# A change to a kernel

A Trainium2 kernel in Tile. Each change is traced through the code before it is run; then its result is given, and at the end why.

## The inputs

From the reference program:

~~~python
kernel_name = 'mk_adj_seq_d1_adj_256_870abe'
def setup_inputs(seed: int = 0):
    np.random.seed(seed)
    _w = jnp.asarray
    def _rec_inputs():
        import jax
        import jax.numpy as jnp
        _gk = jax.random.key(seed)
        x = -9.806e-05 + 1 * jax.random.normal(jax.random.fold_in(_gk, 1), (16, 1024, 256), jnp.float32)
        _a = jax.random.bernoulli(jax.random.fold_in(_gk, 2), 0.00390625, (1024, 1024))
        _a = jnp.logical_or(_a, jnp.swapaxes(_a, -1, -2))
        _a = jnp.logical_or(_a, jnp.eye(1024, dtype=bool))
        _af = _a.astype(jnp.float32)
        _af = _af * jax.random.uniform(jax.random.fold_in(_gk, 3), (1024, 1024), jnp.float32, 0.05, 0.189921)
        adj = _af
        return x, adj
    x, adj = _rec_inputs()
    def _L0_gnn_setup():
        import jax, jax.numpy as jnp
        import numpy as np
        B, C, D = (16, 128, 256)
        key = jax.random.key(seed)
        ks = jax.random.split(key, 12)
        s = 0.05
        return {'h_t': jax.random.normal(ks[0], (B, C, D), jnp.float32), 'A_a': jax.random.normal(ks[1], (C, C), jnp.float32) * s, 'A_m': jax.random.normal(ks[2], (C, C), jnp.float32) * s, 'W1': jax.random.normal(ks[3], (2 * D, D), jnp.float32) * s, 'b1': jax.random.normal(ks[4], (D,), jnp.float32) * s, 'W2': jax.random.normal(ks[5], (D, 1), jnp.float32) * s, 'b2': jax.random.normal(ks[6], (1,), jnp.float32) * s, 'Wa': jax.random.normal(ks[7], (D, D), jnp.float32) * s, 'ba': jax.random.normal(ks[8], (D,), jnp.float32) * s, 'Wm': jax.random.normal(ks[9], (D, D), jnp.float32) * s, 'bm': jax.random.normal(ks[10], (D,), jnp.float32) * s, 'beta1': jnp.float32(1.0), 'beta2': jnp.float32(1.0), 'beta3': jnp.float32(1.0)}
    _L0_gnn_all = _L0_gnn_setup()
    _L0_gnn_in = {k: v for k, v in _L0_gnn_all.items() if k in ('W1', 'b1', 'W2', 'b2', 'Wa', 'ba', 'Wm', 'bm', 'beta1', 'beta2', 'beta3', )}
    del _L0_gnn_all
    return {
        "x": x,
        "adj": adj,
        "L0_gnn_W1": _L0_gnn_in["W1"],
        "L0_gnn_b1": _L0_gnn_in["b1"],
        "L0_gnn_W2": _L0_gnn_in["W2"],
        "L0_gnn_b2": _L0_gnn_in["b2"],
        "L0_gnn_Wa": _L0_gnn_in["Wa"],
        "L0_gnn_ba": _L0_gnn_in["ba"],
        "L0_gnn_Wm": _L0_gnn_in["Wm"],
        "L0_gnn_bm": _L0_gnn_in["bm"],
        "L0_gnn_beta1": _L0_gnn_in["beta1"],
        "L0_gnn_beta2": _L0_gnn_in["beta2"],
        "L0_gnn_beta3": _L0_gnn_in["beta3"],
    }
~~~

## The kernel

This version passes the check below.

~~~python
from contextlib import ExitStack
import concourse.bass as bass
import concourse.tile as tile
from concourse import bass_isa, mybir
from concourse._compat import with_exitstack
from concourse.masks import make_identity
FP = mybir.dt.float32
FR = mybir.dt.float32r
I32 = mybir.dt.int32
AF = mybir.ActivationFunctionType
ALU = mybir.AluOpType
AX = mybir.AxisListType
P = 128
@with_exitstack
def kernel_body(
    ctx: ExitStack,
    tc: tile.TileContext,
    x: bass.AP,
    xT: bass.AP,
    adj: bass.AP,
    adjT: bass.AP,
    W1: bass.AP,
    b1: bass.AP,
    W2: bass.AP,
    b2: bass.AP,
    Wa: bass.AP,
    ba: bass.AP,
    Wm: bass.AP,
    bm: bass.AP,
    beta1: bass.AP,
    beta2: bass.AP,
    beta3: bass.AP,
    out: bass.AP,
):
    nc = tc.nc
    B, N, D = x.shape
    NT = N // P
    DC = D // P
    GB = 4
    NG = B // GB
    GD = GB * D
    W = 64
    NW = P // W
    TW = 5
    E = TW * P
    S = 24
    RC = 5 + S
    BIG = float(N * N)
    assert D == 256 and DC == 2 and NW == 2 and S % 8 == 0
    const = ctx.enter_context(tc.tile_pool(name="const", bufs=1))
    dram = ctx.enter_context(tc.tile_pool(name="dram", bufs=1, space=bass.MemoryType.DRAM))
    table = [dram.tile([N, 2 * GD], FP, name=f"table{g}") for g in range(NG)]
    who = [dram.tile([P, E], FP, name=f"who{w}") for w in range(NT * NW)]
    adj_flat = adjT.rearrange("v (u one) -> (v u) one", one=1)
    x_rows = x.rearrange("b n d -> n b d")
    xT_rows = xT.rearrange("b (c p) n -> p (b c) n", p=P)
    def load_rows(src, n, name):
        t = const.tile([P, n], FP, name=name)
        nc.scalar.dma_start(t, bass.AP(tensor=src.tensor, offset=src.offset, ap=[[0, P], [1, n]]))
        return t
    def load_weights(src, name):
        t = const.tile([P, DC, D], FP, name=name)
        nc.scalar.dma_start(t, src.rearrange("(c p) k -> p c k", p=P))
        return t
    w_u = load_weights(W1[0:D], "w_u")
    w_v = load_weights(W1[D:2 * D], "w_v")
    b1_b = load_rows(b1, D, "b1_b")
    w2_b = load_rows(W2, D, "w2_b")
    b2_b = load_rows(b2, 1, "b2_b")
    def iota(shape, pattern, base, step, name):
        t = const.tile(shape, FP, name=name)
        nc.gpsimd.iota(t, pattern=pattern, base=base, channel_multiplier=step,
                       allow_small_or_imprecise_dtypes=True)
        return t
    ident = const.tile([P, P], FP, name="ident")
    make_identity(nc, ident)
    ones = const.tile([P, 2], FP, name="ones")
    nc.vector.memset(ones[:, 0:1], 1.0)
    nc.vector.memset(ones[:, 1:2], -1.0)
    ukey = const.tile([P, N], FP, name="ukey")
    nc.vector.tensor_tensor_scan(ukey, ones[:, 0:1].to_broadcast([P, N]), ones[:, 1:2].to_broadcast([P, N]),
                                 float(N + 1), ALU.mult, ALU.add)
    slot = iota([P, E], [[1, E]], 0, 0, "slot")
    slot_of = iota([P, TW], [[P, TW]], 0, 1, "slot_of")
    nth = iota([P, S], [[1, S]], 0, 0, "nth")
    place = iota([P, W], [[1, W]], 0, 0, "place")
    row = iota([P, 1], [[0, 1]], 0, 1, "row")
    row_of = iota([P, NW, 2, W], [[W, NW], [0, 2], [1, W]], 0, 0, "row_of")
    mine = const.tile([P, NW, P], FP, name="mine")
    nc.vector.tensor_scalar(mine, row_of.rearrange("p w t v -> p w (t v)"), row, None, ALU.is_equal)
    before = const.tile([P, NW, P], FP, name="before")
    nc.vector.tensor_scalar(before, row_of.rearrange("p w t v -> p w (t v)"), row, None, ALU.is_gt)
    swap = const.tile([P, P], FR, name="swap")
    far = iota([P, NW, W], [[-W, NW], [1, W]], W, 0, "far")
    nc.vector.tensor_scalar(swap, far.rearrange("p w v -> p (w v)"), row, None, ALU.is_equal)
    late = const.tile([P, 1], FP, name="late")
    nc.vector.tensor_scalar(late, row, float(W), None, ALU.is_ge)
    nc.vector.tensor_scalar(before[:, 1, :], before[:, 1, :], late, None, ALU.mult)
    ahead = const.tile([P, NW, W], FP, name="ahead")
    for w in range(NW):
        nc.vector.tensor_copy(ahead[:, w, :], before[:, w, :W])
    uidx = const.tile([P, NT * NW, TW], I32, name="uidx")
    vidx = const.tile([P, NT * NW, TW], I32, name="vidx")
    val = const.tile([P, NT * NW, TW], FP, name="val")
    onehot = const.tile([P, NT * NW, TW, W], mybir.dt.bfloat16, name="onehot")
    thr = const.tile([P, NT], FP, name="thr")
    rest = const.tile([P, NT], FP, name="rest")
    nc.gpsimd.memset(val, 0.0)
    turns = const.tile([P, NT + 1], I32, name="turns")
    main = ctx.enter_context(ExitStack())
    gat = main.enter_context(tc.tile_pool(name="gat", bufs=1))
    one = main.enter_context(tc.tile_pool(name="one", bufs=1))
    big = main.enter_context(tc.tile_pool(name="big", bufs=2))
    pvp = main.enter_context(tc.tile_pool(name="pvp", bufs=NT))
    wk = main.enter_context(tc.tile_pool(name="wk", bufs=3))
    psc = main.enter_context(tc.tile_pool(name="psc", bufs=2, space=bass.MemoryType.PSUM))
    psa = main.enter_context(tc.tile_pool(name="psa", bufs=1, space=bass.MemoryType.PSUM))
    psm = main.enter_context(tc.tile_pool(name="psm", bufs=2, space=bass.MemoryType.PSUM))
    def small(name):
        return psm.tile([P, 512], FP, name="misc")
    def aside(vt):
        return psc.tile([P, GD], FP, name="pc") if vt < EARLY else small("pl")
    def lists(vt):
        key = big.tile([P, N], FP, name="key", bufs=2)
        nc.sync.dma_start(key, adjT[vt * P:(vt + 1) * P, :])
        yield
        R = wk.tile([P, RC], FP, name="R", bufs=2)
        top = R[:, 5:5 + S]
        count = wk.tile([P, 1], FP, name="count", bufs=2)
        unread = one.tile([P, N], mybir.dt.bfloat16, name="unread")
        nc.vector.scalar_tensor_tensor(key, key, 0.0, ukey, ALU.not_equal, ALU.mult)
        nc.scalar.activation(unread, key, AF.Sign, accum_out=count)
        for s in range(0, S, 8):
            yield
            nc.vector.max(top[:, s:s + 8], key)
            if s + 8 < S:
                nc.vector.scalar_tensor_tensor(key, key, top[:, s + 7:s + 8], key, ALU.is_lt, ALU.mult)
        used = wk.tile([P, S], FP, name="used", bufs=2)
        nc.vector.tensor_scalar(used, top, 0.0, None, ALU.is_gt, ALU.add, accum_out=R[:, 0:1])
        nc.vector.memset(R[:, 1:2], 0.0)
        nc.vector.tensor_scalar(R[:, 2:3], row, float(N), float(vt * P * N), ALU.mult, ALU.add)
        nc.vector.memset(R[:, 3:4], 1.0)
        nc.vector.scalar_tensor_tensor(R[:, 4:5], late, -float(W), row, ALU.mult, ALU.add)
        yield
        pw = aside(vt)
        for w in range(NW):
            nc.tensor.matmul(pw[:, w * RC:(w + 1) * RC], mine[:, w, :], R, start=True, stop=True)
        for w in range(NW):
            nc.tensor.matmul(pw[:, NW * RC + w:NW * RC + w + 1], before[:, w, :], R[:, 0:1], start=True, stop=True)
        nc.tensor.matmul(pw[:, NW * RC + NW:NW * RC + NW + 1], ahead.rearrange("p w v -> p (w v)"), R[:, 0:1],
                         start=True, stop=True)
        yield
        Rw = wk.tile([P, NW * RC + NW + 1], FP, name="Rw", bufs=2)
        nc.scalar.copy(Rw, pw[:, :NW * RC + NW + 1])
        held = wk.tile([P, 1], FP, name="held", bufs=2)
        nc.vector.tensor_scalar(held, Rw[:, NW * RC + NW:], -1.0, float(E), ALU.mult, ALU.add)
        nc.vector.tensor_scalar(held, held, 0.0, R[:, 0:1], ALU.max, ALU.min)
        nc.vector.tensor_tensor(rest[:, vt:vt + 1], count, held, ALU.subtract)
        none = wk.tile([P, 1], FP, name="none", bufs=2)
        nc.vector.tensor_scalar(none, held, 0.0, float(N + 1), ALU.is_equal, ALU.mult)
        nc.vector.tensor_scalar(held, held, -1.0, None, ALU.add)
        last = wk.tile([P, 1], FP, name="last", bufs=2)
        nc.vector.scalar_tensor_tensor(used, nth, held, top, ALU.is_equal, ALU.mult, accum_out=last)
        nc.vector.tensor_tensor(thr[:, vt:vt + 1], last, none, ALU.add)
        for w in range(NW):
            i = vt * NW + w
            Rv = Rw[:, w * RC:(w + 1) * RC]
            first = Rw[:, NW * RC + w:NW * RC + w + 1]
            nc.vector.tensor_tensor(Rv[:, 0:1], Rv[:, 0:1], first, ALU.add)
            nc.vector.tensor_copy(Rv[:, 1:2], first)
            early = wk.tile([P, E], FP, name="early", bufs=1)
            nc.vector.tensor_scalar(early, slot, Rv[:, 0:1], None, ALU.is_lt)
            mark = big.tile([P, E], FR, name="made", bufs=1)
            nc.vector.scalar_tensor_tensor(mark, slot, first, early, ALU.is_ge, ALU.mult)
            yield
            nc.sync.dma_start(who[i], mark.bitcast(FP))
            pe = aside(vt)
            for j in range(TW):
                nc.tensor.matmul(pe[:, j * RC:(j + 1) * RC], mark[0:W, j * P:(j + 1) * P].bitcast(FP), Rv[0:W, :],
                                 start=True, stop=True)
            yield
            L = wk.tile([P, TW, RC], FP, name="L", bufs=2)
            nc.scalar.copy(L, pe[:, :TW * RC].rearrange("p (j r) -> p j r", r=RC))
            s_of = wk.tile([P, TW], FP, name="s_of", bufs=2)
            nc.vector.tensor_tensor(s_of, slot_of, L[:, :, 1], ALU.subtract)
            eq = wk.tile([P, TW, S], FP, name="eq", bufs=2)
            nc.vector.tensor_tensor(eq, nth.unsqueeze(1).to_broadcast([P, TW, S]),
                                    s_of.unsqueeze(2).to_broadcast([P, TW, S]), ALU.is_equal)
            nc.vector.tensor_tensor(eq, eq, L[:, :, 5:], ALU.mult)
            k_of = wk.tile([P, TW], FP, name="k_of", bufs=2)
            nc.vector.tensor_reduce(k_of, eq, AX.X, ALU.add)
            nc.vector.tensor_scalar(uidx[:, i, :], k_of, -1.0, float(N), ALU.mult, ALU.add)
            nc.vector.tensor_tensor(k_of, L[:, :, 2], k_of, ALU.subtract)
            nc.vector.scalar_tensor_tensor(k_of, L[:, :, 3], -BIG, k_of, ALU.mult, ALU.add)
            nc.vector.tensor_scalar(vidx[:, i, :], k_of, BIG + N, None, ALU.add)
            nc.vector.tensor_tensor(onehot[:, i], place.unsqueeze(1).to_broadcast([P, TW, W]),
                                    L[:, :, 4:5].to_broadcast([P, TW, W]), ALU.is_equal)
            yield
            for j in range(TW):
                nc.gpsimd.indirect_dma_start(
                    out=val[:, i, j:j + 1], out_offset=None, in_=adj_flat,
                    in_offset=bass.IndirectOffsetOnAxis(ap=vidx[:, i, j:j + 1], axis=0),
                    bounds_check=N * N - 1, oob_is_err=False)
    def count_rest():
        longest = const.tile([P, NT], FP, name="longest")
        nc.gpsimd.partition_all_reduce(longest, rest, P, bass_isa.ReduceOp.max)
        most = const.tile([P, 1], FP, name="most")
        nc.vector.tensor_reduce(most, longest, AX.X, ALU.max)
        nc.vector.tensor_copy(turns[:, :NT], longest)
        nc.vector.tensor_copy(turns[:, NT:], most)
    due = {}
    def after(step, f):
        due.setdefault(step, []).append(f)
    pv, hTs = {}, {}
    def load_hT(k):
        g, nt = divmod(k, NT)
        if g < NG:
            hTs[k] = big.tile([P, GB, DC, P], FP, name="hT")
            nc.sync.dma_start(hTs[k].rearrange("p b c n -> p (b c) n"),
                              xT_rows[:, g * GB * DC:(g + 1) * GB * DC, nt * P:(nt + 1) * P])
    def rows(k):
        g, nt = divmod(k, NT)
        step = yield
        load_hT(k + 1)
        nc.scalar.dma_start(table[g][nt * P:(nt + 1) * P, GD:].rearrange("n (b d) -> n b d", b=GB),
                            x_rows[nt * P:(nt + 1) * P, g * GB:(g + 1) * GB, :])
        hT = hTs.pop(k)
        tab = big.tile([P, GD], FP, name="tab")
        for h in range(2):
            c = slice(2 * h * D, (2 * h + 2) * D)
            for wt in (w_u, w_v):
                p = small("p")
                for bb in range(2):
                    for i in range(DC):
                        nc.tensor.matmul(p[:, bb * D:(bb + 1) * D], hT[:, 2 * h + bb, i, :], wt[:, i, :],
                                         start=(i == 0), stop=(i == DC - 1))
                if wt is w_u:
                    nc.scalar.copy(tab[:, c], p)
                    if h == 1:
                        after(step + 1, lambda: nc.sync.dma_start(table[g][nt * P:(nt + 1) * P, :GD], tab))
                else:
                    def keep(h=h, c=c, p=p):
                        if h == 0:
                            pv[k] = pvp.tile([P, GD], FP, name="pv")
                        nc.vector.tensor_tensor(pv[k][:, c].rearrange("p (b d) -> p b d", b=2),
                                                p.rearrange("p (b d) -> p b d", b=2),
                                                b1_b.unsqueeze(1).to_broadcast([P, 2, D]), ALU.add)
                    after(step + 1, keep)
                if h == 0 or wt is w_u:
                    step = yield
    cuts = {}
    def halves(k):
        top = one.tile([P, GD], FR, name="top")
        nc.scalar.copy(top, pv[k])
        yield
        X = cuts[k] = big.tile([P, NW, GD], FR, name="X")
        low = one.tile([P, GD], FR, name="low")
        nc.vector.tensor_tensor(low, pv[k], top.bitcast(FP), ALU.subtract)
        for w in range(NW):
            s = slice(w * W, (w + 1) * W)
            nc.scalar.copy(X[s, w, :], pv[k][s])
            yield
        for h in range(2):
            c = slice(2 * h * D, (2 * h + 2) * D)
            pl = small("pl")
            nc.tensor.matmul(pl, swap, low[:, c], start=True, stop=True)
            for w in range(NW):
                s = slice((1 - w) * W, (2 - w) * W)
                nc.scalar.copy(X[s, w, c], pl[s])
            yield
        del pv[k]
    NF = 5
    fetched = []
    for i in range(NF):
        t = gat.tile([P, 2 * GD], FP, name=f"fetched{i}")
        nc.gpsimd.memset(t, 0.0)
        fetched.append(t)
    def chain(*gens):
        for gen in gens:
            yield from gen
    EARLY = 4
    engines = mybir.EngineType
    main.enter_context(tc.manual_schedule(
        engines={engines.PE, engines.DVE, engines.Activation, engines.Pool, engines.SP}))
    def do(step):
        for f in due.pop(step, ()):
            f()
    pair = [lists(0), lists(1)]
    next(pair[0])
    load_hT(0)
    next(pair[1])
    all_rows = chain(*[rows(k) for k in range(NG * NT)])
    next(all_rows)
    made = 2
    parts = None
    m = -4 * NT
    while m < 0 or any(pair):
        if m < 0:
            all_rows.send(m - 10)
        if m == 5 - 4 * NT:
            parts = halves(0)
        if parts:
            next(parts, None)
        for i in range(2):
            if pair[i] and not (m < 2 - 4 * NT and i == 1) and next(pair[i], 0) == 0:
                pair[i] = lists(made) if made < EARLY else None
                made += 1
                if pair[i]:
                    next(pair[i])
        do(m - 10)
        m += 1
    do(m - 10)
    w_a = load_weights(Wa, "w_a")
    w_m = load_weights(Wm, "w_m")
    bias = load_rows(bm, D, "bias")
    ba_b = load_rows(ba, D, "ba_b")
    be1 = load_rows(beta1, 1, "be1")
    be2 = load_rows(beta2, 1, "be2")
    be3 = load_rows(beta3, 1, "be3")
    nc.vector.tensor_scalar(ba_b, ba_b, be2, None, ALU.mult)
    nc.vector.scalar_tensor_tensor(bias, bias, be3, ba_b, ALU.mult, ALU.add)
    nc.vector.tensor_scalar(w_a, w_a, be2, None, ALU.mult)
    nc.vector.tensor_scalar(w_m, w_m, be3, None, ALU.mult)
    T = TW * NW
    BS = NG * NT
    def where(n):
        k, s = divmod(n, T)
        g, vt = divmod(k, NT)
        w, j = divmod(s, TW)
        return k, g, vt, w, j
    marks, pcs, accs, hbs, LTs, lefts = {}, {}, {}, {}, {}, {}
    def fetch(n):
        k, g, vt, w, j = where(n)
        nc.gpsimd.indirect_dma_start(
            out=fetched[n % NF], out_offset=None, in_=table[g],
            in_offset=bass.IndirectOffsetOnAxis(ap=uidx[:, vt * NW + w, j:j + 1], axis=0),
            bounds_check=N - 1, oob_is_err=False)
    def load_mark(q):
        marks[q] = big.tile([P, E], FR, name="mark")
        nc.sync.dma_start(marks[q].bitcast(FP), who[q % (NT * NW)])
    def expand(n):
        k, g, vt, w, j = where(n)
        pcs[n] = psc.tile([P, GD], FP, name="pc")
        for h in range(2):
            c = slice(2 * h * D, (2 * h + 2) * D)
            nc.tensor.matmul(pcs[n][:, c], marks[n // TW][:, j * P:(j + 1) * P], cuts[k][:, w, c],
                             start=True, stop=True)
    def left_adj(n):
        k, g, vt, w, j = where(n)
        i = vt * NW + w
        lefts[n] = wk.tile([P, GB, 2, W], FP, name="left")
        nc.scalar.activation(lefts[n][:, :, w, :], onehot[:, i, j, :].unsqueeze(1).to_broadcast([P, GB, W]),
                             AF.Copy, scale=val[:, i, j:j + 1])
    def gate(n):
        k, g, vt, w, j = where(n)
        t = big.tile([P, GB, D], FP, name="t")
        nc.vector.tensor_tensor(t, fetched[n % NF][:, :GD].rearrange("p (b d) -> p b d", b=GB),
                                pcs.pop(n).rearrange("p (b d) -> p b d", b=GB), ALU.add)
        sc = wk.tile([P, GB], FP, name="sc")
        for b in range(GB):
            nc.vector.scalar_tensor_tensor(t[:, b, :], t[:, b, :], 0.0, w2_b,
                                           ALU.max, ALU.mult, accum_out=sc[:, b:b + 1])
        gt = wk.tile([P, GB], FP, name="gt")
        nc.scalar.activation(gt, sc, AF.Sigmoid, bias=b2_b)
        for b in range(GB):
            nc.scalar.activation(lefts[n][:, b, 1 - w, :], lefts[n][:, b, w, :], AF.Copy, scale=gt[:, b:b + 1])
    def aggregate(n):
        k, g, vt, w, j = where(n)
        if j == 0:
            accs[n // TW] = psa.tile([P, GB, D], FP, name="acc")
        left, f = lefts.pop(n), fetched[n % NF]
        for b in range(GB):
            nc.tensor.matmul(accs[n // TW][:, b, :], left[:, b].rearrange("p k v -> p (k v)"),
                             f[:, GD + b * D:GD + (b + 1) * D],
                             start=(j == 0 and b % 2 == 0), stop=(j == TW - 1), skip_group_check=True)
    def window_end(q, step):
        k, w = divmod(q, NW)
        ev = one.tile([P, GB, D], FP, name="ev")
        nc.scalar.copy(ev, accs.pop(q))
        m0, a0 = w * W, (1 - w) * W
        def times_h():
            nc.vector.tensor_tensor(ev[m0:m0 + W], ev[m0:m0 + W], hbs[k][m0:m0 + W], ALU.mult)
        after(step + 1, times_h)
        def turn_over():
            if w == 0:
                LTs[k] = one.tile([P, GB * DC, 2, P], FP, name="LT")
            LT = LTs[k]
            for q in range(2):
                pt = small("pt")
                for i in range(4):
                    b, c = divmod(q * 4 + i, DC)
                    nc.tensor.transpose(pt[:, i * P:(i + 1) * P], ev[:, b, c * P:(c + 1) * P], ident)
                src = pt.rearrange("p (i s) -> p i s", i=4)
                nc.scalar.copy(LT[:, q * 4:q * 4 + 4, 0, w * W:(w + 1) * W], src[:, :, m0:m0 + W])
                nc.scalar.copy(LT[:, q * 4:q * 4 + 4, 1, w * W:(w + 1) * W], src[:, :, a0:a0 + W])
        return turn_over
    def block_end(k, step):
        g, vt = divmod(k, NT)
        hb = hbs[k]
        after(step + 1, lambda: nc.vector.scalar_tensor_tensor(
            hb, hb, be1, bias.unsqueeze(1).to_broadcast([P, GB, D]), ALU.mult, ALU.add))
        for h in range(2):
            pz = small("pz")
            for bb in range(2):
                b = 2 * h + bb
                for i, wt in enumerate((w_m, w_a)):
                    for c in range(DC):
                        nc.tensor.matmul(pz[:, bb * D:(bb + 1) * D], LTs[k][:, b * DC + c, i, :], wt[:, c, :],
                                         start=(i == 0 and c == 0), stop=(i == 1 and c == DC - 1))
                if bb == 0:
                    step = yield
            def add(h=h, pz=pz):
                nc.vector.tensor_tensor(hb[:, 2 * h:2 * h + 2, :], pz.rearrange("p (b d) -> p b d", b=2),
                                        hb[:, 2 * h:2 * h + 2, :], ALU.add)
            after(step + 1, add)
            if h == 1:
                after(step + 2, lambda: nc.sync.dma_start(
                    out[g * GB:(g + 1) * GB, vt * P:(vt + 1) * P, :].rearrange("b p d -> p b d"), hb))
            step = yield
        del hbs[k], LTs[k]
    more = chain(*[lists(vt) for vt in range(EARLY, NT)])
    turn = end = parts = None
    pieces = 4 * NT
    load_mark(0)
    load_mark(1)
    for n in range(2):
        expand(n)
    left_adj(0)
    for n in range(NF):
        fetch(n)
    total = BS * T
    for n in range(total + T):
        k, s = divmod(n, T)
        g, vt = divmod(k, NT)
        if s == 0:
            if k < BS:
                hbs[k] = big.tile([P, GB, D], FP, name="h_blk")
                nc.sync.dma_start(hbs[k], x_rows[vt * P:(vt + 1) * P, g * GB:(g + 1) * GB, :])
            parts = halves(k + 1) if k + 1 < BS else None
        if n % TW == TW - 2 and n + TW < total:
            load_mark(n // TW + 1)
        if 1 <= n <= total:
            aggregate(n - 1)
            if n - 1 + NF < total:
                fetch(n - 1 + NF)
        if n < total:
            gate(n)
            if n + 1 < total:
                left_adj(n + 1)
        do(n)
        if n % TW == 0 and 1 <= n <= total:
            turn = window_end(n // TW - 1, n)
        if n < total:
            next(more, None)
        if s in (2, 8) and turn:
            turn()
            turn = None
        if s == 3 and k > 0:
            end = block_end(k - 1, n)
            next(end)
        elif s in (4, 5, 6) and k > 0:
            end.send(n)
            if s == 6:
                next(end, None)
        if parts and s >= 1:
            next(parts, None)
        if pieces < 4 * min(g + 2, NG) * NT and (s in (0, 1, 7, 9) or s == 8 and vt % 2):
            pieces += 1
            try:
                all_rows.send(n)
            except StopIteration:
                pass
        if n + 2 < total:
            expand(n + 2)
        if n == 60:
            count_rest()
    assert not due and next(more, None) is None
    main.close()
    any_left = nc.values_load(turns[0:1, NT:NT + 1], min_val=0, max_val=N,
                              skip_runtime_bounds_check_because="a count of at most N")
    with tc.If(any_left > 0):
        with ExitStack() as s2:
            fb = s2.enter_context(tc.tile_pool(name="fb", bufs=1))
            fw = s2.enter_context(tc.tile_pool(name="fw", bufs=2))
            fps = s2.enter_context(tc.tile_pool(name="fps", bufs=1, space=bass.MemoryType.PSUM))
            for vt in range(NT):
                hb = fb.tile([P, B, D], FP, name="fb_h")
                nc.sync.dma_start(hb, x_rows[vt * P:(vt + 1) * P, :, :])
                pvb = fb.tile([P, B, D], FP, name="fb_pv")
                for b in range(B):
                    hT = fw.tile([P, DC, P], FP, name="fb_hT")
                    nc.sync.dma_start(hT, xT_rows[:, b * DC:(b + 1) * DC, vt * P:(vt + 1) * P])
                    pp = fps.tile([P, D], FP, name="fb_pp")
                    for c in range(DC):
                        nc.tensor.matmul(pp, hT[:, c, :], w_v[:, c, :], start=(c == 0), stop=(c == DC - 1))
                    nc.vector.tensor_tensor(pvb[:, b, :], pp, b1_b, ALU.add)
                adj_b = fb.tile([P, N], FP, name="fb_adj")
                nc.sync.dma_start(adj_b, adjT[vt * P:(vt + 1) * P, :])
                key = fb.tile([P, N], FP, name="fb_key")
                nc.vector.scalar_tensor_tensor(key, adj_b, 0.0, ukey, ALU.not_equal, ALU.mult)
                nc.vector.scalar_tensor_tensor(key, key, thr[:, vt:vt + 1], key, ALU.is_lt, ALU.mult)
                am = fb.tile([P, 2, B, D], FP, name="fb_am")
                nc.vector.memset(am, 0.0)
                f = fb.tile([P, 2 * GD], FP, name="fb_f")
                nc.vector.memset(f, 0.0)
                n_turns = nc.values_load(turns[0:1, vt:vt + 1], min_val=0, max_val=N,
                                         skip_runtime_bounds_check_because="a count of at most N")
                with tc.For_i(0, n_turns, 1):
                    top = fw.tile([P, 8], FP, name="fb_top")
                    nc.vector.max(top, key)
                    idx = fw.tile([P, 1], I32, name="fb_idx")
                    nc.vector.tensor_scalar(idx, top[:, 0:1], -1.0, float(N), ALU.mult, ALU.add)
                    v1 = fw.tile([P, 1], FP, name="fb_val")
                    pick = fw.tile([P, N], FP, name="fb_pick", bufs=1)
                    nc.vector.scalar_tensor_tensor(pick, ukey, top[:, 0:1], adj_b, ALU.is_equal, ALU.mult,
                                                   accum_out=v1)
                    nc.vector.scalar_tensor_tensor(key, key, top[:, 0:1], key, ALU.is_lt, ALU.mult)
                    for g in range(NG):
                        nc.gpsimd.indirect_dma_start(
                            out=f, out_offset=None, in_=table[g],
                            in_offset=bass.IndirectOffsetOnAxis(ap=idx, axis=0),
                            bounds_check=N - 1, oob_is_err=False)
                        sc = fw.tile([P, GB], FP, name="fb_sc")
                        for b in range(GB):
                            hid = fw.tile([P, D], FP, name="fb_hid")
                            nc.vector.tensor_tensor(hid, f[:, b * D:(b + 1) * D], pvb[:, g * GB + b, :], ALU.add)
                            nc.vector.scalar_tensor_tensor(hid, hid, 0.0, w2_b, ALU.max, ALU.mult,
                                                           accum_out=sc[:, b:b + 1])
                        wt = fw.tile([P, GB], FP, name="fb_wt")
                        nc.scalar.activation(wt, sc, AF.Sigmoid, bias=b2_b)
                        nc.vector.tensor_scalar(wt, wt, v1, None, ALU.mult)
                        for b in range(GB):
                            hu = f[:, GD + b * D:GD + (b + 1) * D]
                            gb = g * GB + b
                            nc.vector.scalar_tensor_tensor(am[:, 0, gb, :], hu, v1, am[:, 0, gb, :],
                                                           ALU.mult, ALU.add)
                            nc.vector.scalar_tensor_tensor(am[:, 1, gb, :], hu, wt[:, b:b + 1], am[:, 1, gb, :],
                                                           ALU.mult, ALU.add)
                nc.vector.tensor_tensor(am[:, 0], am[:, 0], hb, ALU.mult)
                ob = out[:, vt * P:(vt + 1) * P, :].rearrange("b p d -> p b d")
                nc.sync.dma_start(hb, ob)
                for b in range(B):
                    pt = fps.tile([P, 2, DC, P], FP, name="fb_pt")
                    lt = fw.tile([P, 2, DC, P], FP, name="fb_lt")
                    for k in range(2):
                        for c in range(DC):
                            nc.tensor.transpose(pt[:, k, c, :], am[:, k, b, c * P:(c + 1) * P], ident)
                    nc.vector.tensor_copy(lt, pt)
                    pz = fps.tile([P, D], FP, name="fb_pz")
                    for k, w in enumerate((w_m, w_a)):
                        for c in range(DC):
                            nc.tensor.matmul(pz, lt[:, k, c, :], w[:, c, :],
                                             start=(k == 0 and c == 0), stop=(k == 1 and c == DC - 1))
                    nc.vector.tensor_tensor(hb[:, b, :], pz, hb[:, b, :], ALU.add)
                nc.sync.dma_start(ob, hb)
_W = ["W1", "b1", "W2", "b2", "Wa", "ba", "Wm", "bm", "beta1", "beta2", "beta3"]
_OUTS = [((16, 1024, 256), "float32")]
def kernel(**inputs):
    import numpy as _np
    import concourse.bacc as _bacc
    import concourse.tile as _tile
    from concourse import mybir as _mybir
    from concourse.bass_utils import run_bass_kernel_spmd as _run
    nc = _bacc.Bacc("TRN2", target_bir_lowering=False, num_devices=1)
    x, adj = _np.asarray(inputs["x"]), _np.asarray(inputs["adj"])
    laid = {"x": x, "xT": x.transpose(0, 2, 1), "adj": adj, "adjT": adj.T}
    for name in _W:
        a = _np.asarray(inputs["L0_gnn_" + name])
        laid[name] = a if name in ("W1", "Wa", "Wm") else a.reshape(-1)
    arrays, args = {}, []
    for name, a in laid.items():
        a = _np.ascontiguousarray(a)
        arrays[f"in_{name}_dram"] = a
        args.append(nc.dram_tensor(f"in_{name}_dram", a.shape, _mybir.dt.from_np(a.dtype), kind="ExternalInput").ap())
    for i, (shape, dtype) in enumerate(_OUTS):
        dt = _mybir.dt.from_np(_np.dtype(dtype))
        args.append(nc.dram_tensor(f"out_{i}_dram", shape, dt, kind="ExternalOutput").ap())
    with _tile.TileContext(nc) as tc:
        kernel_body(tc, *args)
    r = _run(nc, [arrays], core_ids=[0])
    return r.results[0]["out_0_dram"]
~~~

## The check

Each version is built for the chip and then run in the instruction-level simulator with its race detector on. The run must end, and the outputs must be finite and agree with the reference within bounds. A version can fail by a data race, a semaphore race, a deadlock, NaN or inf, wrong values, a read of memory that it has not written, or a refusal by the build. The simulator fills memory that was never written with NaN and refuses most reads of bytes that still belong to an earlier tile. Tile gives a tile its slot at its first write; tiles of one tag take their slots in the order in which the code first writes them, while other ready work may be reordered; a deadlock over slots is found when the kernel is built. The race detector takes semaphore waits and drains, with what follows from them, as order. Queue order serves between TensorE's matmuls and transposes, except in the row-tile case below; on another engine it does not order a compute instruction's write after an earlier compute instruction's read, whatever the distance. It also counts as data races, when nothing orders them, two engines on one PSUM bank and 32-partition quadrant, reads included; two matmuls from different row tiles of one tiling mode into one bank and quadrant; and two Pool instructions in which different Q7 cores both read or both write the same 16 partitions, the cores being counted from each operand's start partition. A wait on an engine's compute instruction covers its earlier compute instructions. Most reads of SBUF or PSUM bytes last written under another tensor's name are refused, padding included.

## Change 1, to the kernel above

~~~diff
--- before.py
+++ after.py
@@ -3,7 +3,6 @@
 import concourse.tile as tile
 from concourse import bass_isa, mybir
 from concourse._compat import with_exitstack
-from concourse.masks import make_identity
 FP = mybir.dt.float32
 FR = mybir.dt.float32r
 I32 = mybir.dt.int32
@@ -50,7 +49,7 @@
     const = ctx.enter_context(tc.tile_pool(name="const", bufs=1))
     dram = ctx.enter_context(tc.tile_pool(name="dram", bufs=1, space=bass.MemoryType.DRAM))
     table = [dram.tile([N, 2 * GD], FP, name=f"table{g}") for g in range(NG)]
-    who = [dram.tile([P, E], FP, name=f"who{w}") for w in range(NT * NW)]
+    who = [dram.tile([W, E], FP, name=f"who{w}") for w in range(NT * NW)]
     adj_flat = adjT.rearrange("v (u one) -> (v u) one", one=1)
     x_rows = x.rearrange("b n d -> n b d")
     xT_rows = xT.rearrange("b (c p) n -> p (b c) n", p=P)
@@ -67,38 +66,36 @@
     b1_b = load_rows(b1, D, "b1_b")
     w2_b = load_rows(W2, D, "w2_b")
     b2_b = load_rows(b2, 1, "b2_b")
-    def iota(shape, pattern, base, step, name):
-        t = const.tile(shape, FP, name=name)
-        nc.gpsimd.iota(t, pattern=pattern, base=base, channel_multiplier=step,
-                       allow_small_or_imprecise_dtypes=True)
-        return t
-    ident = const.tile([P, P], FP, name="ident")
-    make_identity(nc, ident)
-    ones = const.tile([P, 2], FP, name="ones")
+    def fixed(shape, name, dt=FP):
+        return const.tile(shape, dt, name=name)
+    ones = fixed([P, 2], "ones")
     nc.vector.memset(ones[:, 0:1], 1.0)
     nc.vector.memset(ones[:, 1:2], -1.0)
-    ukey = const.tile([P, N], FP, name="ukey")
+    ukey = fixed([P, N], "ukey")
     nc.vector.tensor_tensor_scan(ukey, ones[:, 0:1].to_broadcast([P, N]), ones[:, 1:2].to_broadcast([P, N]),
                                  float(N + 1), ALU.mult, ALU.add)
-    slot = iota([P, E], [[1, E]], 0, 0, "slot")
-    slot_of = iota([P, TW], [[P, TW]], 0, 1, "slot_of")
-    nth = iota([P, S], [[1, S]], 0, 0, "nth")
-    place = iota([P, W], [[1, W]], 0, 0, "place")
-    row = iota([P, 1], [[0, 1]], 0, 1, "row")
-    row_of = iota([P, NW, 2, W], [[W, NW], [0, 2], [1, W]], 0, 0, "row_of")
-    mine = const.tile([P, NW, P], FP, name="mine")
-    nc.vector.tensor_scalar(mine, row_of.rearrange("p w t v -> p w (t v)"), row, None, ALU.is_equal)
-    before = const.tile([P, NW, P], FP, name="before")
-    nc.vector.tensor_scalar(before, row_of.rearrange("p w t v -> p w (t v)"), row, None, ALU.is_gt)
-    swap = const.tile([P, P], FR, name="swap")
-    far = iota([P, NW, W], [[-W, NW], [1, W]], W, 0, "far")
-    nc.vector.tensor_scalar(swap, far.rearrange("p w v -> p (w v)"), row, None, ALU.is_equal)
-    late = const.tile([P, 1], FP, name="late")
+    upto = fixed([P, E], "upto")
+    nc.vector.tensor_scalar(upto, ukey[:, :E], -1.0, float(N), ALU.mult, ALU.add)
+    rows32 = fixed([P, 32], "rows32")
+    nc.vector.transpose(rows32, upto[:, :32])
+    row = rows32[:, 0:1]
+    for q in range(1, P // 32):
+        sl = slice(32 * q, 32 * q + 32)
+        nc.vector.tensor_scalar(row[sl], row[sl], float(32 * q), None, ALU.add)
+    late = fixed([P, 1], "late")
     nc.vector.tensor_scalar(late, row, float(W), None, ALU.is_ge)
-    nc.vector.tensor_scalar(before[:, 1, :], before[:, 1, :], late, None, ALU.mult)
-    ahead = const.tile([P, NW, W], FP, name="ahead")
+    ahead = fixed([P, P], "ahead")
+    nc.vector.tensor_scalar(ahead[:, :W], upto[:, :W], row, None, ALU.is_gt)
+    nc.vector.tensor_scalar(ahead[:, W:], upto[:, W:P], row, late, ALU.is_gt, ALU.mult)
+    slot_of = fixed([P, NW, TW], "slot_of")
     for w in range(NW):
-        nc.vector.tensor_copy(ahead[:, w, :], before[:, w, :W])
+        nc.vector.tensor_scalar(slot_of[:, w, :], upto[:, :TW], float(P), row, ALU.mult, ALU.add)
+    swap = fixed([P, P], "swap", FR)
+    for w in range(NW):
+        nc.vector.tensor_scalar(swap[:, w * W:(w + 1) * W], upto[:, (1 - w) * W:(2 - w) * W], row, None, ALU.is_equal)
+    ident = fixed([P, P], "ident")
+    nc.vector.tensor_scalar(ident, upto[:, :P], row, None, ALU.is_equal)
+    slot, nth, place = upto, upto[:, :S], upto[:, :W]
     uidx = const.tile([P, NT * NW, TW], I32, name="uidx")
     vidx = const.tile([P, NT * NW, TW], I32, name="vidx")
     val = const.tile([P, NT * NW, TW], FP, name="val")
@@ -137,73 +134,68 @@
                 nc.vector.scalar_tensor_tensor(key, key, top[:, s + 7:s + 8], key, ALU.is_lt, ALU.mult)
         used = wk.tile([P, S], FP, name="used", bufs=2)
         nc.vector.tensor_scalar(used, top, 0.0, None, ALU.is_gt, ALU.add, accum_out=R[:, 0:1])
-        nc.vector.memset(R[:, 1:2], 0.0)
         nc.vector.tensor_scalar(R[:, 2:3], row, float(N), float(vt * P * N), ALU.mult, ALU.add)
         nc.vector.memset(R[:, 3:4], 1.0)
         nc.vector.scalar_tensor_tensor(R[:, 4:5], late, -float(W), row, ALU.mult, ALU.add)
         yield
         pw = aside(vt)
-        for w in range(NW):
-            nc.tensor.matmul(pw[:, w * RC:(w + 1) * RC], mine[:, w, :], R, start=True, stop=True)
-        for w in range(NW):
-            nc.tensor.matmul(pw[:, NW * RC + w:NW * RC + w + 1], before[:, w, :], R[:, 0:1], start=True, stop=True)
-        nc.tensor.matmul(pw[:, NW * RC + NW:NW * RC + NW + 1], ahead.rearrange("p w v -> p (w v)"), R[:, 0:1],
-                         start=True, stop=True)
-        yield
-        Rw = wk.tile([P, NW * RC + NW + 1], FP, name="Rw", bufs=2)
-        nc.scalar.copy(Rw, pw[:, :NW * RC + NW + 1])
+        nc.tensor.matmul(pw[:, 0:1], ahead, R[:, 0:1], start=True, stop=True)
+        yield
+        first = R[:, 1:2]
+        nc.vector.tensor_copy(first, pw[:, 0:1])
         held = wk.tile([P, 1], FP, name="held", bufs=2)
-        nc.vector.tensor_scalar(held, Rw[:, NW * RC + NW:], -1.0, float(E), ALU.mult, ALU.add)
+        nc.vector.tensor_scalar(held, first, -1.0, float(E), ALU.mult, ALU.add)
         nc.vector.tensor_scalar(held, held, 0.0, R[:, 0:1], ALU.max, ALU.min)
+        nc.vector.tensor_tensor(R[:, 0:1], R[:, 0:1], first, ALU.add)
         nc.vector.tensor_tensor(rest[:, vt:vt + 1], count, held, ALU.subtract)
+        early = wk.tile([P, E], FP, name="early", bufs=1)
+        nc.vector.tensor_scalar(early, slot, R[:, 0:1], None, ALU.is_lt)
         none = wk.tile([P, 1], FP, name="none", bufs=2)
         nc.vector.tensor_scalar(none, held, 0.0, float(N + 1), ALU.is_equal, ALU.mult)
         nc.vector.tensor_scalar(held, held, -1.0, None, ALU.add)
+        mark = big.tile([P, E], FP, name="made", bufs=1)
+        nc.vector.scalar_tensor_tensor(mark, slot, first, early, ALU.is_ge, ALU.mult)
         last = wk.tile([P, 1], FP, name="last", bufs=2)
         nc.vector.scalar_tensor_tensor(used, nth, held, top, ALU.is_equal, ALU.mult, accum_out=last)
         nc.vector.tensor_tensor(thr[:, vt:vt + 1], last, none, ALU.add)
+        yield
+        pe = aside(vt)
         for w in range(NW):
-            i = vt * NW + w
-            Rv = Rw[:, w * RC:(w + 1) * RC]
-            first = Rw[:, NW * RC + w:NW * RC + w + 1]
-            nc.vector.tensor_tensor(Rv[:, 0:1], Rv[:, 0:1], first, ALU.add)
-            nc.vector.tensor_copy(Rv[:, 1:2], first)
-            early = wk.tile([P, E], FP, name="early", bufs=1)
-            nc.vector.tensor_scalar(early, slot, Rv[:, 0:1], None, ALU.is_lt)
-            mark = big.tile([P, E], FR, name="made", bufs=1)
-            nc.vector.scalar_tensor_tensor(mark, slot, first, early, ALU.is_ge, ALU.mult)
-            yield
-            nc.sync.dma_start(who[i], mark.bitcast(FP))
-            pe = aside(vt)
+            sl = slice(w * W, (w + 1) * W)
+            nc.sync.dma_start(who[vt * NW + w], mark[sl])
             for j in range(TW):
-                nc.tensor.matmul(pe[:, j * RC:(j + 1) * RC], mark[0:W, j * P:(j + 1) * P].bitcast(FP), Rv[0:W, :],
+                n = w * TW + j
+                nc.tensor.matmul(pe[:, n * RC:(n + 1) * RC], mark[sl, j * P:(j + 1) * P], R[sl, :],
                                  start=True, stop=True)
-            yield
-            L = wk.tile([P, TW, RC], FP, name="L", bufs=2)
-            nc.scalar.copy(L, pe[:, :TW * RC].rearrange("p (j r) -> p j r", r=RC))
-            s_of = wk.tile([P, TW], FP, name="s_of", bufs=2)
-            nc.vector.tensor_tensor(s_of, slot_of, L[:, :, 1], ALU.subtract)
-            eq = wk.tile([P, TW, S], FP, name="eq", bufs=2)
-            nc.vector.tensor_tensor(eq, nth.unsqueeze(1).to_broadcast([P, TW, S]),
-                                    s_of.unsqueeze(2).to_broadcast([P, TW, S]), ALU.is_equal)
-            nc.vector.tensor_tensor(eq, eq, L[:, :, 5:], ALU.mult)
-            k_of = wk.tile([P, TW], FP, name="k_of", bufs=2)
-            nc.vector.tensor_reduce(k_of, eq, AX.X, ALU.add)
-            nc.vector.tensor_scalar(uidx[:, i, :], k_of, -1.0, float(N), ALU.mult, ALU.add)
-            nc.vector.tensor_tensor(k_of, L[:, :, 2], k_of, ALU.subtract)
-            nc.vector.scalar_tensor_tensor(k_of, L[:, :, 3], -BIG, k_of, ALU.mult, ALU.add)
-            nc.vector.tensor_scalar(vidx[:, i, :], k_of, BIG + N, None, ALU.add)
-            nc.vector.tensor_tensor(onehot[:, i], place.unsqueeze(1).to_broadcast([P, TW, W]),
-                                    L[:, :, 4:5].to_broadcast([P, TW, W]), ALU.is_equal)
-            yield
+        yield
+        M = NW * TW
+        L = wk.tile([P, M, RC], FP, name="L", bufs=2)
+        nc.scalar.copy(L, pe[:, :M * RC].rearrange("p (j r) -> p j r", r=RC))
+        s_of = wk.tile([P, M], FP, name="s_of", bufs=2)
+        nc.vector.tensor_tensor(s_of, slot_of.rearrange("p w j -> p (w j)"), L[:, :, 1], ALU.subtract)
+        eq = wk.tile([P, M, S], FP, name="eq", bufs=1)
+        nc.vector.tensor_tensor(eq, nth.unsqueeze(1).to_broadcast([P, M, S]),
+                                s_of.unsqueeze(2).to_broadcast([P, M, S]), ALU.is_equal)
+        nc.vector.tensor_tensor(eq, eq, L[:, :, 5:], ALU.mult)
+        k_of = wk.tile([P, M], FP, name="k_of", bufs=2)
+        nc.vector.tensor_reduce(k_of, eq, AX.X, ALU.add)
+        sl = slice(vt * NW, (vt + 1) * NW)
+        nc.vector.tensor_scalar(uidx[:, sl].rearrange("p w j -> p (w j)"), k_of, -1.0, float(N), ALU.mult, ALU.add)
+        nc.vector.tensor_tensor(k_of, L[:, :, 2], k_of, ALU.subtract)
+        nc.vector.scalar_tensor_tensor(k_of, L[:, :, 3], -BIG, k_of, ALU.mult, ALU.add)
+        nc.vector.tensor_scalar(vidx[:, sl].rearrange("p w j -> p (w j)"), k_of, BIG + N, None, ALU.add)
+        yield
+        nc.vector.tensor_tensor(onehot[:, sl].rearrange("p w j v -> p (w j) v"),
+                                place.unsqueeze(1).to_broadcast([P, M, W]),
+                                L[:, :, 4:5].to_broadcast([P, M, W]), ALU.is_equal)
+        for i in range(vt * NW, (vt + 1) * NW):
             for j in range(TW):
                 nc.gpsimd.indirect_dma_start(
                     out=val[:, i, j:j + 1], out_offset=None, in_=adj_flat,
                     in_offset=bass.IndirectOffsetOnAxis(ap=vidx[:, i, j:j + 1], axis=0),
                     bounds_check=N * N - 1, oob_is_err=False)
+    longest = const.tile([P, NT], FP, name="longest")
     def count_rest():
-        longest = const.tile([P, NT], FP, name="longest")
-        nc.gpsimd.partition_all_reduce(longest, rest, P, bass_isa.ReduceOp.max)
         most = const.tile([P, 1], FP, name="most")
         nc.vector.tensor_reduce(most, longest, AX.X, ALU.max)
         nc.vector.tensor_copy(turns[:, :NT], longest)
@@ -226,10 +218,19 @@
                             x_rows[nt * P:(nt + 1) * P, g * GB:(g + 1) * GB, :])
         hT = hTs.pop(k)
         tab = big.tile([P, GD], FP, name="tab")
-        for h in range(2):
-            c = slice(2 * h * D, (2 * h + 2) * D)
-            for wt in (w_u, w_v):
-                p = small("p")
+        def keep(c, p):
+            if c.start == 0:
+                pv[k] = pvp.tile([P, GD], FP, name="pv")
+            m = (c.stop - c.start) // D
+            nc.vector.tensor_tensor(pv[k][:, c].rearrange("p (b d) -> p b d", b=m),
+                                    p.rearrange("p (b d) -> p b d", b=m),
+                                    b1_b.unsqueeze(1).to_broadcast([P, m, D]), ALU.add)
+        for wt in (w_u, w_v):
+            for h in range(2):
+                c = slice(2 * h * D, (2 * h + 2) * D)
+                if wt is w_v and g == 0 and h == 0:
+                    both = psa.tile([P, GD], FP, name="acc")
+                p = both[:, c] if wt is w_v and g == 0 else small("p")
                 for bb in range(2):
                     for i in range(DC):
                         nc.tensor.matmul(p[:, bb * D:(bb + 1) * D], hT[:, 2 * h + bb, i, :], wt[:, i, :],
@@ -238,14 +239,10 @@
                     nc.scalar.copy(tab[:, c], p)
                     if h == 1:
                         after(step + 1, lambda: nc.sync.dma_start(table[g][nt * P:(nt + 1) * P, :GD], tab))
-                else:
-                    def keep(h=h, c=c, p=p):
-                        if h == 0:
-                            pv[k] = pvp.tile([P, GD], FP, name="pv")
-                        nc.vector.tensor_tensor(pv[k][:, c].rearrange("p (b d) -> p b d", b=2),
-                                                p.rearrange("p (b d) -> p b d", b=2),
-                                                b1_b.unsqueeze(1).to_broadcast([P, 2, D]), ALU.add)
-                    after(step + 1, keep)
+                elif g:
+                    after(step + 1, lambda c=c, p=p: keep(c, p))
+                elif h == 1:
+                    after(step + 1, lambda both=both: keep(slice(0, GD), both))
                 if h == 0 or wt is w_u:
                     step = yield
     cuts = {}
@@ -291,36 +288,42 @@
     next(pair[1])
     all_rows = chain(*[rows(k) for k in range(NG * NT)])
     next(all_rows)
-    made = 2
+    made, at = 2, 0
     parts = None
-    m = -4 * NT
-    while m < 0 or any(pair):
-        if m < 0:
-            all_rows.send(m - 10)
-        if m == 5 - 4 * NT:
+    OP = 4 * NT
+    for m in range(OP):
+        all_rows.send(m - OP - 10)
+        if m == 5:
             parts = halves(0)
         if parts:
             next(parts, None)
-        for i in range(2):
-            if pair[i] and not (m < 2 - 4 * NT and i == 1) and next(pair[i], 0) == 0:
+        for _ in range((m + 1) * 9 * EARLY // OP - m * 9 * EARLY // OP):
+            i = at % 2 if pair[at % 2] else (at + 1) % 2
+            at += 1
+            if pair[i] and next(pair[i], 0) == 0:
                 pair[i] = lists(made) if made < EARLY else None
                 made += 1
                 if pair[i]:
                     next(pair[i])
-        do(m - 10)
-        m += 1
-    do(m - 10)
-    w_a = load_weights(Wa, "w_a")
-    w_m = load_weights(Wm, "w_m")
-    bias = load_rows(bm, D, "bias")
-    ba_b = load_rows(ba, D, "ba_b")
-    be1 = load_rows(beta1, 1, "be1")
-    be2 = load_rows(beta2, 1, "be2")
-    be3 = load_rows(beta3, 1, "be3")
-    nc.vector.tensor_scalar(ba_b, ba_b, be2, None, ALU.mult)
-    nc.vector.scalar_tensor_tensor(bias, bias, be3, ba_b, ALU.mult, ALU.add)
-    nc.vector.tensor_scalar(w_a, w_a, be2, None, ALU.mult)
-    nc.vector.tensor_scalar(w_m, w_m, be3, None, ALU.mult)
+        do(m - OP - 10)
+        if m == OP - 8:
+            w_a = load_weights(Wa, "w_a")
+            w_m = load_weights(Wm, "w_m")
+            bias = load_rows(bm, D, "bias")
+            ba_b = load_rows(ba, D, "ba_b")
+            be1 = load_rows(beta1, 1, "be1")
+            be2 = load_rows(beta2, 1, "be2")
+            be3 = load_rows(beta3, 1, "be3")
+    for i in range(2):
+        for _ in pair[i] or ():
+            pass
+    do(-10)
+    def scale_late():
+        nc.vector.tensor_scalar(ba_b, ba_b, be2, None, ALU.mult)
+        nc.vector.scalar_tensor_tensor(bias, bias, be3, ba_b, ALU.mult, ALU.add)
+        nc.vector.tensor_scalar(w_a, w_a, be2, None, ALU.mult)
+        nc.vector.tensor_scalar(w_m, w_m, be3, None, ALU.mult)
+    after(3, scale_late)
     T = TW * NW
     BS = NG * NT
     def where(n):
@@ -337,7 +340,9 @@
             bounds_check=N - 1, oob_is_err=False)
     def load_mark(q):
         marks[q] = big.tile([P, E], FR, name="mark")
-        nc.sync.dma_start(marks[q].bitcast(FP), who[q % (NT * NW)])
+        src = who[q % (NT * NW)]
+        for h in range(2):
+            nc.scalar.dma_start(marks[q][h * W:(h + 1) * W].bitcast(FP), src)
     def expand(n):
         k, g, vt, w, j = where(n)
         pcs[n] = psc.tile([P, GD], FP, name="pc")
@@ -437,8 +442,6 @@
                 hbs[k] = big.tile([P, GB, D], FP, name="h_blk")
                 nc.sync.dma_start(hbs[k], x_rows[vt * P:(vt + 1) * P, g * GB:(g + 1) * GB, :])
             parts = halves(k + 1) if k + 1 < BS else None
-        if n % TW == TW - 2 and n + TW < total:
-            load_mark(n // TW + 1)
         if 1 <= n <= total:
             aggregate(n - 1)
             if n - 1 + NF < total:
@@ -447,10 +450,12 @@
             gate(n)
             if n + 1 < total:
                 left_adj(n + 1)
+        if n % TW == TW - 1 and n // TW + 2 < total // TW:
+            load_mark(n // TW + 2)
         do(n)
         if n % TW == 0 and 1 <= n <= total:
             turn = window_end(n // TW - 1, n)
-        if n < total:
+        if 0 < n < total and s != 8:
             next(more, None)
         if s in (2, 8) and turn:
             turn()
@@ -473,7 +478,8 @@
         if n + 2 < total:
             expand(n + 2)
         if n == 60:
-            count_rest()
+            nc.gpsimd.partition_all_reduce(longest, rest, P, bass_isa.ReduceOp.max)
+            after(n + 12, count_rest)
     assert not due and next(more, None) is None
     main.close()
     any_left = nc.values_load(turns[0:1, NT:NT + 1], min_val=0, max_val=N,
~~~

### Trace

1. Hunks in order.
- The `make_identity` import is removed.
- `who` becomes `[W, E]` = [64, 640].
- The constants are rebuilt on VectorE: `upto`, `rows32`, `row`, `late`, `ahead`, `slot_of`, `swap`, `ident`.
- In `lists`: one prefix matmul; one `mark` for both windows; ten matmuls into one `pe`; `L`, `eq` and `k_of` widened to M = 10; `longest` moved out of `count_rest`.
- In `rows`: the loops are swapped; for g = 0 the `w_v` product goes to `both` (pool `psa`, tag `acc`).
- The prologue is repaced, the weight loads move to m = 24, and `scale_late` runs at step 3.
- `load_mark` issues two half DMAs from ScalarE.
- Main loop: `load_mark` timing, pacing of `more`, all-reduce at n = 60, `count_rest` at 72.

2. Constants. `ukey` holds 1024, 1023, and so on, so `upto[p, j] = j`. The VectorE transpose works in 32×32 blocks, so `rows32[p, 0] = p mod 32`; adding `32 * q` gives `row = p`. Each `row[sl]` starts at 32, 64 or 96 and covers 32 partitions with one input. `ident` and `swap` (p = 64 + v for w = 0, p = v for w = 1) match the old values. `slot_of = 128 j + p` is unchanged.

3. Does `ahead` keep its direction? The old line compared the column index against `row` with `is_gt`: `before[p, w, v] = (64w + v > p)`, masked by `late` for w = 1. The new `ahead[:, :W]` is `(j > p)` for j < 64, and `ahead[:, W:]` is `(j > p) * late`. As `lhsT`, output row j sums counts over p < j inside its own window. Same prefix as before.

4. `R[:, 1:2]` loses its memset. The matmul `pw[:, 0:1], ahead, R[:, 0:1]` reads column 0 only. `tensor_copy(first, pw[:, 0:1])` writes column 1 before `R[sl, :]` is read. `held` takes `R[:, 0:1]` before `first` is added to it, which is the old count. No unwritten column reaches the `pe` matmuls.

5. The `pe` matmuls: `nc.tensor.matmul(pe[:, n * RC:(n + 1) * RC], mark[sl, j * P:(j + 1) * P], R[sl, :], start=True, stop=True)`, with RC = 29.
- w = 0, j = 0: operands on partitions 0–63, output columns 0–28.
- w = 0, j = 4: partitions 0–63, columns 116–144.
- w = 1, j = 0: partitions 64–127, columns 145–173.
- w = 1, j = 4: partitions 64–127, columns 261–289.

The highest byte is 290 × 4 = 1160, below 2048. All ten outputs lie in the first bank of `pe`, whether `aside(vt)` yields a `pc` tile (vt < 4, two banks) or a `misc` tile (one bank). All write 128 partitions, so all four quadrants.

6. Are these different row tiles? The Trainium skill, "TensorE: Matmul & The Clock Gate", states that the tile's row comes from the partition at which `lhsT` and `rhs` start, and that matmuls in distinct row groups run concurrently. The w = 0 matmuls have K = 64 at row 0; the w = 1 matmuls have K = 64 at row 64. Both have 128 columns, so the tiling mode is the same and the row tile differs. The old code used `mark[0:W, ...]` and `Rv[0:W, :]` for both windows, each with its own `pe`, so it had one row tile only.

7. Does a wait separate n = 4 from n = 5? No `yield` lies inside the `for w` loop, so the two are neighbours on TensorE. Matmul n = 5 reads `mark` and `R`, last written by VectorE before n = 0; those waits concern VectorE, not the completion of n = 4. The `dma_start(who[...], mark[sl])` between them runs on the sync queue and only reads `mark`. The output columns are disjoint, so no data dependence joins them, and Tile gives two TensorE instructions on one bank queue order only. The check does not accept queue order across row tiles. The Trainium skill, "PSUM — Partial Sum Buffer", records that two TensorE writes from different row tiles of one tiling mode into one bank and quadrant collide, and that software must synchronise them. The pair is unordered, first in `lists(0)`.

8. Could the build stop earlier on a slot cycle? PSUM use: `pc` 2 × 2 banks, `acc` 2 banks, `misc` 2 × 1 bank, total 8; `both` is [128, 1024] fp32, the same 4 KiB as `acc`. `both` of block k is first written at piece 3 and freed by `keep` one step after piece 4; the next `both` comes two pieces later. `do(-10)` frees the last before `aggregate(0)`. For g > 0 the `misc` tiles run u0, u1, v0, v1. At n = 0 and 1 pieces u0 and u1 are copied at once. v0 at n = 7 is kept at n = 8, inside `do(8)`, before `turn()`. v1 at n = 9 is kept at 10. When s = 8 also sends, `turn()` precedes it and `more` is skipped; at most one held tile plus one new one is live. A `more` step at s = 2 allocates `pw` or `pe` and frees it only at s = 3, while `turn()` takes two `pt` tiles between. The first `pt` takes the other slot, is copied and freed, and the second reuses it if that slot is free. The Trainium skill does not say which free slot Tile picks; a free pool serves here. No cycle follows from the printed lines.

9. Generator counts. `lists` now has 9 yields: load, three in the `max` loop, then five. The prologue makes 36 calls, and the drain loop has nothing left to finish. `more` needs 36 yields plus an end; it advances at n = 1 onward, except s = 8, so nine per ten steps. `lists(4)` ends near n = 11, `lists(7)` near n = 41, well ahead of `fetch` for vt = 4 at n = 36 and vt = 7 at n = 66. `rest` is complete before n = 60, and `count_rest` runs at 72.

10. `load_mark`. At n = 4, `load_mark(2)` takes the slot of `marks[0]`, last read by `expand(4)` at n = 2. `expand(10)` needs it at n = 8. The last load is q = 63 at n = 309, with `total // TW` = 64. Both halves receive the 64 rows of `who`, which equals the old duplicated layout. `who[8]` is written by about n = 8 and loaded at n = 34.

11. `scale_late` runs in `do(3)`; `block_end` first reads `w_m`, `w_a` and `bias` at n = 13. SBUF change is small: several constants go, `L`, `eq` and `rows32` grow by a few KiB at most.

12. Weighing. The values trace correctly, and no refusal or slot cycle follows from the printed lines, though step 8 leaves a small chance. The cross-row-tile writes into one bank of `pe` occur in every `lists` call, on every schedule, first in the prologue. The forecast is a data race on PSUM.

Verdict before the run: it fails with a data race (chance of passing: 7 in 100).

### Result

The version failed with a data race.

~~~text
PsumBankConflict: PSUM bank conflict (core 0): PE WRITE(pc_329) and the earlier PE WRITE(pc_329) both use PSUM bank 0, partitions 0-31, and nothing orders them: the earlier instruction is PE instruction #57 and engine PE is only synchronized with PE instructions through #38. PSUM collision: two Tensor Engine matmuls from different row tiles (stationary operands at SBUF partitions 0 and 64, tiling mode 64x128) write the same PSUM bank quadrant (partitions 0-127 and 0-127) without ordering. The PE array runs different row tiles of one tiling mode concurrently; on trn2 this is NRT error 1004 (PSUM_COLLISION) at 4 or more fp32 columns per matmul and silently wrong sums at 1-2 columns.
Prior Instruction I-335 :  PE Matmult out=[dt.float32@pc_329_set+116:[[1024, 128], [1, 29]]] in=[dt.float32@R_176_set:[[29, 64], [1, 29]], dt.float32@made_298_set+512:[[640, 64], [1, 128]]] start_tensor_calc=True stop_tensor_calc=True tile_size=(64, 128) tile_position=(0, 0) 
Current Instruction I-337 :  PE Matmult out=[dt.float32@pc_329_set+145:[[1024, 128], [1, 29]]] in=[dt.float32@R_176_set+1856:[[29, 64], [1, 29]], dt.float32@made_298_set+40960:[[640, 64], [1, 128]]] start_tensor_calc=True stop_tensor_calc=True tile_size=(64, 128) tile_position=(64, 0) 
~~~

## Trying a fix

Steps 5 to 7 found this fault. The earlier write, I-335, at `pe` column 116, is n = 4 on row tile 0; I-337, at column 145, is n = 5 on row tile 64. Both hit bank 0 of `pc_329`. Each window needs its own PSUM tile, evacuated before another list step runs.

~~~diff
--- before.py
+++ after.py
@@ -160,16 +160,15 @@
         nc.vector.tensor_tensor(thr[:, vt:vt + 1], last, none, ALU.add)
         yield
-        pe = aside(vt)
+        M = NW * TW
+        L = wk.tile([P, M, RC], FP, name="L", bufs=2)
         for w in range(NW):
+            pe = aside(vt)
             sl = slice(w * W, (w + 1) * W)
             nc.sync.dma_start(who[vt * NW + w], mark[sl])
             for j in range(TW):
-                n = w * TW + j
-                nc.tensor.matmul(pe[:, n * RC:(n + 1) * RC], mark[sl, j * P:(j + 1) * P], R[sl, :],
+                nc.tensor.matmul(pe[:, j * RC:(j + 1) * RC], mark[sl, j * P:(j + 1) * P], R[sl, :],
                                  start=True, stop=True)
-        yield
-        M = NW * TW
-        L = wk.tile([P, M, RC], FP, name="L", bufs=2)
-        nc.scalar.copy(L, pe[:, :M * RC].rearrange("p (j r) -> p j r", r=RC))
+            nc.scalar.copy(L[:, w * TW:(w + 1) * TW, :], pe[:, :TW * RC].rearrange("p (j r) -> p j r", r=RC))
+        yield
         s_of = wk.tile([P, M], FP, name="s_of", bufs=2)
         nc.vector.tensor_tensor(s_of, slot_of.rearrange("p w j -> p (w j)"), L[:, :, 1], ALU.subtract)
~~~

Two live PSUM tiles share no bank, and a reused slot waits for the ScalarE copy that follows the other window's matmuls, so the row tiles are apart or ordered. Each copy stands directly behind its matmuls, so one free slot suffices and no `pe` is held over a yield. The yield count stays nine and `L` keeps its layout. The earlier copies could upset a slot order, and later code had not been reached in simulation; both risks look modest. Chance of passing: 83 in 100.

The patched version passed the check.

The run confirms the cause and shows that nothing else in change 1 fails the check, although the patched version was not run on a chip. The patch cures the fault: each window's matmuls write a tile of their own. It gives up the shared `pe` and the single copy into `L`. For vt < 4, the second bank of one `pc` tile could hold window 1; a `misc` tile has one bank.

## Why change 1 failed

The rule stands in the message and in the Trainium skill, "PSUM — Partial Sum Buffer": different row tiles of one tiling mode may not write one bank and quadrant without synchronization. At 29 columns per matmul, above 4, a chip would likewise raise error 1004. The original kernel was protected by `mark[0:W, ...]` and `Rv[0:W, :]`, which put both windows on row tile 0.

The trace in hindsight. Steps 5 to 7 decided it. False or inexact steps:
- Step 8, "A `more` step at s = 2 allocates `pw` or `pe`": it allocates neither. `more` advances nine times per ten steps and `lists` has nine yields, so `pw` always comes at s = 6 and `pe` at s = 9, and neither is held across `turn()`.
- Step 10, "`who[8]` is written by about n = 8", is only inexact: it is n = 9, the eighth advance of `more`.
- Step 11, `bias` first read "at n = 13": its read is deferred by `after(step + 1, ...)` to n = 14. Nor does `eq` grow in total: it doubles in size while its `bufs` fall from 2 to 1.

Step 8 rested on a guess about slot choice; the build succeeded, so no slot cycle exists. The values traced in steps 2 to 4 are borne out by the patched version, which passed.

To carry over. When a change slices matmul operands by partition (here 0 and 64) and sends the results to one PSUM tile, compute each matmul's row tile and bank: different row tiles of one tiling mode in one bank and quadrant need a wait, an explicit drain or separate banks, even with disjoint columns.
